# A change to a kernel

A Trainium2 kernel in raw Bass. Each change is traced through the code before it is run; then its result is given, and at the end why.

## The kernel

This version passes the check below. Parts that the changes do not touch are left out, as marked.

~~~python
import itertools
import numpy as np
import concourse.bass as bass
from concourse import mybir
from contextlib import ExitStack
def gnn_layers(nc, x_pad, src_t, src_late, dst_t, w_t, We, be, W1, W2, b2, vectors, eps, out):
    fp32 = mybir.dt.float32
    bf16 = mybir.dt.bfloat16
    fp32r = mybir.dt.float32r
    i32 = mybir.dt.int32
    ALU = mybir.AluOpType
    ACT = mybir.ActivationFunctionType
    P = 128
    L, D, _ = W1.shape
    C = D // P
    N = out.shape[0]
    BLOCKS = x_pad.shape[0] // P
    T_PAD = src_t.shape[1]
    EDGES = 32 * N
    WIN, RUN, MARGIN = 32, 4, 16
    PAIR = 16
    WINDOWS = PAIR // RUN
    STEP = 2 * PAIR
    HALF = P // 2
    T = -(-EDGES // P)
    LAST = T - (BLOCKS - 1) * STEP
    assert T_PAD == BLOCKS * STEP and STEP * P == P * EDGES // N
    QUADS = STEP // 4
# ... lines 29 to 35 left out
    def quads_of(pair, runs, tiles, sizes):
# ... lines 37 to 39 left out
        return [[(pair * PAIR + 4 * q + k, pair * PAIR + j, window[j]) for k, j in enumerate(turns[end - size:end])]
                for q, (size, end) in enumerate(zip(sizes, ends))]
    RUNS = list(range(0, PAIR, RUN))
    FULL = quads_of(0, RUNS, PAIR, [4] * 4) + quads_of(1, RUNS, PAIR, [4] * 4)
    PARTS = 2
    PRODUCTS = [(part, b) for part in range(PARTS) for b in range(BLOCKS)]
    SHORT = LAST - PAIR
    SHORT_RUNS = [-(-SHORT * g // WINDOWS) for g in range(WINDOWS)]
    FINAL = quads_of(0, RUNS, PAIR, [4] * 4) + quads_of(1, SHORT_RUNS, SHORT, [SHORT - 6, 3, 2, 1])
    W2_SLOT = STEP - 4
    FINAL[7] = [(W2_SLOT - 2 + k, tile, win) for k, (_, tile, win) in enumerate(FINAL[7])]
    assert all(slot < W2_SLOT for quad in FINAL for slot, _, _ in quad)
    assert len({slot for quad in FINAL for slot, _, _ in quad}) == LAST
    STEPS = [FULL] * (BLOCKS - 1) + [FINAL]
    def pe_quads(l, i):
# ... lines 55 to 62 stand in the diff
    COLUMNS = {(i, q): k for k, (_, _, i, q) in enumerate(BY_TILE)}
    assert all(place in COLUMNS for tiles in PE_TILES for place in tiles)
    PE_DONE = [sum(len(tiles) for tiles in PE_TILES[:l]) for l in range(L + 1)]
    def shares_of(l):
        shares, done = {}, -2 if l else -1
        for k, (i, q) in enumerate(PE_TILES[l]):
            due = QUADS * i + q - 2
            places = range(done + 1, due + 1)
            cuts = [len(PRODUCTS) * m // len(places) for m in range(len(places) + 1)]
            for place, a, z in zip(places, cuts, cuts[1:]):
                shares[place] = (k, PRODUCTS[a:z])
                if k > 1:
                    bank_read = PE_TILES[l][k - 2]
                    assert place >= QUADS * bank_read[0] + bank_read[1]
            done = due
# ... lines 78 to 87 left out
    with ctx:
        def sb(name, shape, dt=fp32):
            return ctx.enter_context(nc.sbuf_tensor(name, shape, dt))
        def sem(name):
            return ctx.enter_context(nc.semaphore(name))
        rows = sb("rows", [P, STEP, D])
        onehot = sb("onehot", [P, 2, PAIR, WIN])
# ... lines 95 to 98 left out
        src_padded = sb("src_padded", [P, PAIR], i32)
        src_onehot = sb("src_onehot", [P, 2, BLOCKS, P], fp32r)
        hT = sb("hT", [P, C, GUARD - MARGIN + BLOCKS * P])
        W1_sb = sb("W1_sb", [P, C, D])
        W2_sb = rows[:, W2_SLOT:W2_SLOT + C, :]
        b2_bc = sb("b2_bc", [P, D])
        be_bc = sb("be_bc", [P, D])
        We_bc = sb("We_bc", [P, D])
        pair_sb = sb("pair_sb", [P, 2, D])
        carry = sb("carry", [P, D])
        u = sb("u", [P, D])
        uT = sb("uT", [P, C, P])
        src_all = sb("src_all", [P, T_PAD], i32)
        def early(c, k, n=T_PAD):
            return hT[:, c, GUARD + k:GUARD + k + n]
        dst_all = early(0, C * P).bitcast(i32)
        w_all = early(1, C * P)
# ... lines 116 to 122 stand in the diff
            return late.bitcast(bf16).rearrange("p (t n) -> p t n", n=WIN)
        negw_all = sb("negw_all", [P, T_PAD])
        row_all = sb("row_all", [P, T_PAD])
        local_all = sb("local_all", [P, T_PAD])
        cols = sb("cols", [P, P])
        part = sb("part", [P, 1])
        place_in = sb("place_in", [P, 1])
        target = sb("target", [P, 2 * BLOCKS])
        ident = sb("ident", [P, P])
        place = sb("place", [P, 3, P + PLACED])
        ones = early(0, C * P + T_PAD, P)
        node = sb("node", [P, BLOCKS])
        mask = sb("mask", [P, BLOCKS])
        mask_lo = sb("mask_lo", [P, BLOCKS])
# ... lines 137 to 140 left out
        w_sum = sb("w_sum", [P, BLOCKS])
# ... lines 142 to 171 left out
        base_ps = h_ps[:, :, :].rearrange("p c n -> p (c n)")[:, 0:T_PAD]
        be_ps = uT_ps[:, :, :].rearrange("p c n -> p (c n)")
        w_ps = h_ps[:, 0, 0:6]
        w_sum_ps = h_ps[:, 0, 8:11]
        def place0(i, n=PLACED):
            return place[:, i % 3, 0:n]
        def place1(i, a, z):
            return place[:, i % 3, P + a:P + z]
        x_loaded = [sem(f"x_loaded{k}") for k in range(BLOCKS // 2)]
        dst_loaded = sem("dst_loaded")
        w_loaded = sem("w_loaded")
        src_loaded = sem("src_loaded")
        be_loaded = sem("be_loaded")
        We_loaded = sem("We_loaded")
        iotas = sem("iotas")
        cleared = sem("cleared")
        prep = sem("prep")
# ... lines 189 to 199 stand in the diff
        w_shifted = sem("w_shifted")
        w_placed = sem("w_placed")
        w_sum_ready = sem("w_sum_ready")
        src_padded_ready = sem("src_padded_ready")
        src_cols_ready = sem("src_cols_ready")
        src_turned = sem("src_turned")
        src_rows_ready = sem("src_rows_ready")
        src_spread = sem("src_spread")
        src_bc_ready = sem("src_bc_ready")
        consts_ready = sem("consts_ready")
        x_reloaded = [sem(f"x_reloaded{k}") for k in range(BLOCKS // 2)]
        src_onehot_ready = sem("src_onehot_ready")
        tile_gathered = sem("tile_gathered")
        hi_ready = sem("hi_ready")
        lo_ready = sem("lo_ready")
        be_added = sem("be_added")
        W2_loaded = sem("W2_loaded")
# ... lines 217 to 222 left out
        landed = [sem(f"landed{q}") for q in range(QUADS)]
        v_ready = [sem(f"v_ready{q}") for q in range(QUADS)]
        quad_summed = [sem(f"quad_summed{q}") for q in range(QUADS)]
# ... lines 226 to 229 left out
        u_scaled = sem("u_scaled")
        u_ready = sem("u_ready")
# ... lines 232 to 266 left out
        def table_stage(b):
            return rows[:, STEP // 2 + b, :]
# ... lines 269 to 278 left out
        def landed_count(q, l, i):
            return (sum(step[q] for layer in LANDINGS[:l] for step in layer)
                    + sum(step[q] for step in LANDINGS[l][:i + 1]))
        spread_banks = [y_ps[0], y_ps[1], pair_ps[0]]
        SPREADS = -(-len(COLUMNS) // C)
        ORDER = [BLOCKS - 1] + list(range(BLOCKS - 1))
        MORE_WRITES = WRITES + 16 * len(real_rows(ORDER[-1]))
# ... lines 286 to 294 left out
        def hi_part(k):
            b = ORDER[k]
            nc.scalar.copy(table_parts[:, 0, b, :], table_stage(b)).then_inc(hi_ready, 1)
        def lo_part(engine, ops, k, n, ready):
            b = ORDER[k]
            engine.wait_ge(hi_ready, n + k + 1)
            ops.tensor_tensor(table_parts[:, 1, b, :], table_stage(b), table_parts[:, 0, b, :],
                              ALU.subtract).then_inc(ready, 1)
# ... lines 303 to 305 left out
        def _(sp):
            sp.dma_start(src_all[:, :], src_t).then_inc(src_loaded, 16)
            sp.dma_start(dst_all[:, :], dst_t).then_inc(dst_loaded, 16)
            sp.dma_start(w_all[:, :], w_t).then_inc(w_loaded, 16)
            sp.dma_start(be_bc[:, :], be[0:1, :].to_broadcast([P, D])).then_inc(be_loaded, 16)
            sp.dma_start(We_bc[:, :], We[0:1, :].to_broadcast([P, D])).then_inc(We_loaded, 16)
            x_blocks = x_pad.rearrange("(b p) d -> p b d", p=P)
            for k in x_order:
                sp.dma_start(x_now[:, 2 * k:2 * k + 2, :], x_blocks[:, 2 * k:2 * k + 2, :]).then_inc(x_loaded[k], 16)
            def write_block(b, part=slice(0, D)):
                for a, z, n in real_rows(b):
                    sp.dma_start(table[n:n + z - a, part], rows[a:z, STEP // 2 + b, part]).then_inc(table_written, 16)
            for k, b in enumerate(ORDER):
                sp.wait_ge(staged, k + 1)
                write_block(b)
            for l in range(L):
                sp.wait_ge(params_free, 3 * l + 3)
                sp.dma_start(eps_cur[:, :], eps[l:l + 1, :].to_broadcast([P, 1])).then_inc(params_loaded, 16)
                sp.dma_start(vec[:, :, :], vectors[l:l + 1, :, :, :].rearrange("o p v c -> p (o v) c")).then_inc(params_loaded, 16)
                sp.dma_start(W1_sb[:, :, :], W1[l:l + 1, :, :].rearrange("o (c p) d -> p (o c) d", p=P)).then_inc(params_loaded, 16)
# ... lines 326 to 332 stand in the diff
                        sp.dma_start(x_now[:, 2 * k:2 * k + 2, :],
                                     x_blocks[:, 2 * k:2 * k + 2, :]).then_inc(x_reloaded[k], 16)
                    for k, b in enumerate(ORDER):
                        sp.wait_ge(ln_ready, k + 1)
                        for a, z, n in real_rows(b):
                            sp.dma_start(out[n:n + z - a, :], rows[a:z, b, :]).then_inc(out_written, 16)
                else:
                    sp.dma_start(We_bc[:, :], We[l + 1:l + 2, :].to_broadcast([P, D])).then_inc(We_loaded, 16)
                    for k, b in enumerate(ORDER[:-1]):
                        sp.wait_ge(staged, BLOCKS * (l + 1) + k + 1)
                        write_block(b)
                    sp.wait_ge(half_staged, l + 1)
                    write_block(ORDER[-1], HALVES[0])
                    sp.wait_ge(staged, BLOCKS * (l + 2))
                    write_block(ORDER[-1], HALVES[1])
            sp.wait_ge(table_written, WRITES + (L - 1) * MORE_WRITES)
            sp.wait_ge(out_written, WRITES)
        @block.gpsimd
        def _(pool):
# ... lines 352 to 357 left out
            nc.gpsimd.iota(starts[:, :], [[HALF, 2 * BLOCKS], [0, PAIR]], base=0, channel_multiplier=0,
                           allow_small_or_imprecise_dtypes=True).then_inc(iotas, 1)
            nc.gpsimd.memset(hT[:, :, 0:GUARD], 0.0).then_inc(cleared, 1)
            def gather_quad(q, l, i, source, places):
                for slot, tile, _ in STEPS[i][q]:
                    if tile in ON_PE[l][i]:
                        continue
                    t = STEP * i + tile
                    nc.gpsimd.indirect_dma_start(
                        rows[:, slot, :], None, source,
                        bass.IndirectOffsetOnAxis(places[:, t:t + 1], 0)).then_inc(landed[q], 16)
            pool.wait_ge(src_loaded, 16)
            pool.wait_ge(src_padded_ready, 1)
            for q in range(FROM_X):
                gather_quad(q, 0, 0, x_pad[:, :], src_padded)
            pool.wait_ge(flag_ready, 1)
            slow = pool.value_load(flag[0:1, 0:1], min_val=0, max_val=1)
# ... lines 375 to 387 stand in the diff
                for q in range(FROM_X):
                    pool.wait_ge(landed[q], landed_count(q, 0, 0))
                for l in range(L):
                    layer_begins(l)
                    with pool.Fori(0, T) as t:
                        pool.wait_ge(slow_cols, T * l + t + 1)
                        pool.sem_inc(slow_waited, 1)
                        nc.gpsimd.indirect_dma_start(
                            rows[:, 0, :], None, table[:, :],
                            bass.IndirectOffsetOnAxis(src_one[:, 0:1], 0)).then_inc(slow_landed, 16)
# ... lines 398 to 406 stand in the diff
            act.wait_ge(iotas, 1)
            keep_consts()
            act.wait_ge(be_loaded, 16)
            nc.scalar.copy(be_ps, be_bc[:, :])
            act.wait_ge(We_loaded, 16)
            nc.scalar.copy(We_ps[:, :], We_bc[:, :]).then_inc(We_ready, 1)
            act.wait_ge(src_turned, 1)
            nc.scalar.copy(src_rows, y_ps[1][0:len(COLUMNS), 0:P]).then_inc(src_rows_ready, 1)
            def keep_spread(m):
                act.wait_ge(src_spread, m + 1)
                k, z = C * m, min(C * m + C, len(COLUMNS))
                nc.scalar.copy(src_bc[:, k:z, :].rearrange("q b p -> q (b p)"),
                               spread_banks[m % 3][:, 0:(z - k) * P]).then_inc(src_bc_ready, 1)
            def copy_w(b):
                act.wait_ge(w_summed[0], b + 2)
                act.wait_ge(w_summed[1], b + 2)
                for h in range(2):
                    nc.scalar.mul(pair_w[:, h, :], w_ps[:, 3 * h:3 * h + 3], -1.0).then_inc(w_copied, 1)
            def next_w(b):
                act.wait_ge(w_copied, 2 * b)
# ... lines 427 to 439 stand in the diff
                act.wait_ge(block_summed, n + 1)
                nc.scalar.activation(u[:, :], x_now[:, i, :], ACT.Identity, scale=eps1[:, 0:1]).then_inc(u_scaled, 1)
            def slow_scale_u(n, i):
                act.wait_ge(block_summed, n + 1)
                nc.scalar.copy(w_sum_cur[:, :], w_sum[:, bass.ds(i, 1)])
                nc.scalar.activation(u[:, :], x_now[:, bass.ds(i, 1), :].rearrange("p o d -> p (o d)"),
                                     ACT.Identity, scale=eps1[:, 0:1]).then_inc(u_scaled, 1)
            def copy_pair(h, n, summed, value):
                act.wait_ge(block_summed, n + 1)
                act.wait_ge(summed, value)
                nc.scalar.copy(pair_sb[:, h, :], pair_ps[h][:, :]).then_inc(pair_copied[h], 1)
            def finish_block(n):
                act.wait_ge(block_summed, n + 2)
                act.wait_ge(h_summed, n + 1)
                nc.scalar.copy(uT[:, :, :], uT_ps[:, :, :]).then_inc(uT_copied, 1)
# ... lines 455 to 466 left out
                        h_ps[:, c, :], ACT.Identity, bias=vec[:, 0, c:c + 1])
                last.then_inc(h_copied, 1)
            act.wait_ge(flag_ready, 1)
            slow = act.value_load(flag[0:1, 0:1], min_val=0, max_val=1)
            def layer_begins(l):
                act.wait_ge(params_loaded, PARAMS * (l + 1))
                nc.scalar.activation(eps1[:, :], eps_cur[:, :], ACT.Identity, bias=1.0).then_inc(eps_ready, 1)
                act.wait_ge(eps_ready, l + 1)
            def edges(l):
                for i in range(BLOCKS):
                    n = BLOCKS * l + i
                    if 0 < i:
                        copy_pair(1, n - 1, quad_summed[7], n + 1)
                    if l == 0:
# ... lines 481 to 493 stand in the diff
                    scale_u(n, i)
                    copy_pair(0, n, quad_summed[3], n + 2)
                    if 0 < i:
                        finish_h(n - 1, i - 1)
                copy_pair(1, n, quad_summed[7], n + 2)
                finish_block(n)
                act.wait_ge(h_copied, n + 1)
                nc.scalar.activation(unread[:, :], eps_col[:, :], ACT.Sqrt)
            def slow_edges(l):
                act.wait_ge(src_loaded, 16)
                act.wait_ge(negw_ready, 1)
                with act.Fori(0, T) as t:
                    act.wait_ge(slow_done, T * l + t + 1)
                    nc.scalar.copy(src_one[:, :], src_all[:, bass.ds(t, 1)])
                    nc.scalar.copy(row_one[:, :], row_all[:, bass.ds(t, 1)])
                    nc.scalar.copy(negw_one[:, :], negw_all[:, bass.ds(t, 1)]).then_inc(slow_cols, 1)
# ... lines 510 to 514 left out
            def dense(l):
# ... lines 516 to 523 left out
                def bn_relus(m):
                    for k, (place, c) in enumerate(HR_ORDER):
                        if place == m or m == 0 and place < AHEAD:
# ... lines 527 to 533 left out
                            bn_relu(ORDER[place], c)
                def prepare_layer():
                    act.wait_ge(We_loaded, 16 * (l + 2))
                    nc.scalar.copy(We_ps[:, :], We_bc[:, :]).then_inc(We_ready, 1)
                relu_places = [0] + list(range(AHEAD, BLOCKS))
                if l == L - 1:
                    def ln_std_of(k):
                        b = ORDER[k]
# ... lines 542 to 550 left out
                else:
                    def keep_block(k):
                        b = ORDER[k]
# ... lines 554 to 569 left out
                act.sem_inc(params_free, 1)
# ... lines 571 to 573 left out
                    edges(l)
                    dense(l)
            with act.Else():
                for l in range(L):
                    layer_begins(l)
                    slow_edges(l)
                    dense(l)
        @block.vector
        def _(dve):
            done = [0]
            def then_wait(ins):
                done[0] += 1
                ins.then_inc(prep, 1)
                dve.wait_ge(prep, done[0])
            nc.vector.memset(ones[:, :], 1.0)
# ... lines 589 to 595 stand in the diff
            dve.wait_ge(src_loaded, 16)
            nc.vector.tensor_scalar(src_padded[:, :], src_all[:, 0:PAIR], float(MARGIN), None,
                                    ALU.add).then_inc(src_padded_ready, 1)
            dve.wait_ge(dst_loaded, 16)
            then_wait(nc.vector.tensor_scalar(row_all[:, :], dst_all[:, :], float(MARGIN), None, ALU.add))
            dve.sem_inc(row_ready, 1)
            dve.wait_ge(iotas, 1)
            then_wait(nc.vector.tensor_tensor(rest[:, :], row_all[:, :], starts[:, :], ALU.subtract))
            then_wait(nc.vector.tensor_scalar(local_all[:, :], rest[:, :], 0.0, None, ALU.is_lt))
            then_wait(nc.vector.scalar_tensor_tensor(rest[:, :], rest[:, :], float(PLACED - 1), local_all[:, :],
                                                     ALU.is_gt, ALU.add))
            dve.wait_ge(base_spread, 1)
            whole = T - SHORT
            def window_begins(a, z, run):
                first = base_ps[:, a:z].rearrange("p (r k) -> p r k", k=run)[:, :, 0:1]
                return first.to_broadcast([P, (z - a) // run, run])
            def local_of(a, z, run):
                return nc.vector.tensor_tensor(
                    local_all[:, a:z].rearrange("p (r k) -> p r k", k=run),
                    row_all[:, a:z].rearrange("p (r k) -> p r k", k=run), window_begins(a, z, run), ALU.subtract)
            local_of(0, whole, RUN)
            for g, (a, z) in enumerate(zip(SHORT_RUNS, SHORT_RUNS[1:] + [T_PAD - whole])):
                last = local_of(whole + a, whole + z, z - a)
            then_wait(last)
            then_wait(nc.vector.scalar_tensor_tensor(rest[:, :], local_all[:, :], 0.0, rest[:, :], ALU.is_lt, ALU.add))
            nc.vector.scalar_tensor_tensor(rest[:, :], local_all[:, :], float(WIN - 1), rest[:, :],
# ... lines 622 to 636 left out
            for _, group in itertools.groupby(BY_TILE, key=lambda place: place[:2]):
                (tile, _, i, q), steps = (places := list(group))[0], len(places)
                k, t = COLUMNS[i, q], STEP * i + tile
                nc.vector.tensor_copy(src_cols[:, k:k + steps], src_all[:, t:t + 2 * STEP * (steps - 1) + 1:2 * STEP])
                assert [place[2] for place in places] == list(range(i, i + 2 * steps, 2))
# ... lines 642 to 644 left out
            then_wait(nc.vector.tensor_scalar(ok[:, :], pair_ps[1][:, 0:1], 0.0, None, ALU.is_equal))
            nc.vector.tensor_scalar(flag[:, :], ok[0:1, 0:1], 0.0, None, ALU.is_equal).then_inc(flag_ready, 1)
            nc.vector.tensor_scalar(mask_lo[:, :], node[:, :], 0.0, None, ALU.is_ge)
            windows = [slice(WIN * g, WIN * (g + 1)) for g in range(WINDOWS)]
            for g, at in enumerate(windows):
                last = nc.vector.tensor_scalar(place_in[at, :], part[at, :], float(-WIN * g), None, ALU.add)
            then_wait(last)
            nc.vector.scalar_tensor_tensor(mask[:, :], node[:, :], float(N), mask_lo[:, :], ALU.is_lt, ALU.mult)
            for g, at in enumerate(windows):
                nc.vector.tensor_scalar(target[at, 0:2 * BLOCKS - 1], base_ps[at, RUNS[g]:whole:PAIR],
                                        place_in[at, 0:1], None, ALU.add)
                first = whole + SHORT_RUNS[g]
                last = nc.vector.tensor_scalar(target[at, 2 * BLOCKS - 1:2 * BLOCKS], base_ps[at, first:first + 1],
                                               place_in[at, 0:1], None, ALU.add)
            then_wait(last)
            then_wait(nc.vector.tensor_tensor(target[:, :], target[:, :], starts[:, 0:T_PAD:PAIR], ALU.subtract))
# ... lines 661 to 666 stand in the diff
                return nc.vector.tensor_reduce(w_sum[:, b:b + 1], w_sum_ps, mybir.AxisListType.X, ALU.add)
            dve.wait_ge(w_loaded, 16)
            then_wait(nc.vector.tensor_scalar(negw_all[:, :], w_all[:, :], -1.0, None, ALU.mult))
            dve.sem_inc(negw_ready, 1)
            dve.wait_ge(be_loaded, 16)
# ... lines 672 to 691 stand in the diff
                    for slot, tile, _ in STEPS[i][q]:
                        if tile not in ON_PE[l][i]:
                            last = nc.vector.tensor_tensor(rows[:, slot, :], be_ps, rows[:, slot, :], ALU.add)
                    last.then_inc(be_added, 1)
                    dve.wait_ge(be_added, q + 1)
                for slot, tile, _ in STEPS[i][q]:
                    t = STEP * i + tile
                    We_of, row = We_ps[:, :], rows[:, slot, :]
                    if tile in ON_PE[l][i]:
                        k = PE_TILES[l].index((i, q))
                        dve.wait_ge(tile_gathered, PE_DONE[l] + k + 1)
                        We_of, row = We_bc[:, :], y_ps[k % 2][:, :]
                    last = nc.vector.scalar_tensor_tensor(rows[:, slot, :], We_of, negw_all[:, t:t + 1], row,
                                                          ALU.mult, ALU.max)
# ... lines 706 to 724 left out
            def bn_scales(l, g):
# ... lines 726 to 734 left out
                nc.vector.tensor_tensor(bn_bias[:, f], vec[:, 2, f], bn_shift[:, f], ALU.subtract).then_inc(bn_ready, 1)
            def kept_stats(i):
                for c in range(C):
                    last = nc.vector.bn_stats(stats[:, c, i, :], hT[:, c, P * i:P * (i + 1)])
                return last
            def edge_step(l, i):
                n = BLOCKS * l + i
                for h in range(2):
                    dve.wait_ge(quad_summed[4 * h + 3], n + 1)
                    tiles = SHORT if i == BLOCKS - 1 and h == 1 else PAIR
                    make_onehot(onehot[:, h, 0:tiles, :], STEP * i + h * PAIR, tiles).then_inc(onehot_ready, 1)
                    for q in range(4 * h, 4 * h + 4):
                        messages(q, l, i)
                        if q in pe_quads(l, i):
                            k = PE_TILES[l].index((i, q)) + 2
# ... lines 750 to 757 stand in the diff
                            dve.wait_ge(src_bc_ready, SPREADS)
# ... lines 759 to 773 stand in the diff
                            make_place(i + 1)
                        if q == 7 and i == BLOCKS - 1:
                            dve.wait_ge(h_copied, n + 1)
                            kept_stats(i)
                            late_stats(BLOCKS, GUARD + (BLOCKS - 2) * P, GUARD - MARGIN + (BLOCKS - 1) * P)
            dve.wait_ge(cleared, 1)
            dve.wait_ge(flag_ready, 1)
            slow = dve.value_load(flag[0:1, 0:1], min_val=0, max_val=1)
            def layer_begins(l):
                dve.wait_ge(x_updated, BLOCKS * l + 1)
                dve.wait_ge(We_ready, l + 1)
                dve.wait_ge(consts_ready, l + 1)
            def edges(l):
                if l:
# ... lines 788 to 795 left out
                    else:
                        dve.wait_ge(h_summed, BLOCKS * l + BLOCKS + 1)
                    nc.vector.tensor_scalar(
                        hT[:, c, GUARD - MARGIN + (BLOCKS - 1) * P:GUARD - MARGIN + BLOCKS * P], last_h(c),
                        vec[:, 0, c:c + 1], None, ALU.add).then_inc(h_part_copied if c < C - 1 else h_copied, 1)
                    if c < C - 1:
                        dve.wait_ge(h_part_copied, (C - 1) * l + c + 1)
                    else:
                        dve.wait_ge(h_copied, BLOCKS * l + BLOCKS + 1)
                    if c == FEW:
                        bn_scales(l, 0)
                    nc.vector.bn_stats(stats[:, c, BLOCKS + 1, :],
                                       hT[:, c, GUARD - MARGIN + (BLOCKS - 1) * P:GUARD + N]).then_inc(stats_done, 1)
                    mean_and_variance(l, c)
# ... lines 810 to 818 stand in the diff
                for q in range(FROM_X):
                    dve.wait_ge(landed[q], landed_count(q, 0, 0))
                dve.wait_ge(table_written, MORE_WRITES * l + WRITES)
                nc.vector.memset(sums, 0.0).then_inc(slow_cleared, 1)
                dve.wait_ge(slow_cleared, l + 1)
                with dve.Fori(0, T) as t:
                    k0 = (2 + BLOCKS) * (T * l + t)
                    dve.wait_ge(slow_landed, 16 * (T * l + t + 1))
                    nc.vector.scalar_tensor_tensor(rows[:, 0, :], We_ps[:, :], negw_one[:, 0:1], rows[:, 0, :],
                                                   ALU.mult, ALU.max).then_inc(slow_chain, 1)
                    dve.wait_ge(slow_chain, k0 + 1)
                    nc.vector.scalar_tensor_tensor(rows[:, 1, :], We_ps[:, :], negw_one[:, 0:1], rows[:, 0, :],
                                                   ALU.mult, ALU.subtract).then_inc(slow_chain, 1)
                    for b in range(BLOCKS):
# ... lines 833 to 837 left out
                        nc.vector.tensor_tensor(sums[:, b, :], sums[:, b, :], y_ps[0][:, :],
                                                ALU.subtract).then_inc(slow_chain, 1)
                    dve.wait_ge(slow_chain, k0 + 2 + BLOCKS)
                    dve.sem_inc(slow_done, 1)
# ... lines 842 to 852 left out
                dve.sem_inc(h_part_copied, C - 1)
# ... lines 854 to 857 left out
            def dense(l):
# ... lines 859 to 869 left out
                if l == L - 1:
                    def ln_second(k, b):
# ... lines 872 to 874 left out
                        nc.vector.tensor_scalar(y_stage(b), table_stage(b), ln_mv[:, b, 0:1], ln_rstd[:, b:b + 1],
                                                ALU.subtract, ALU.mult).then_inc(ln_ready, 1)
                    for k, b in enumerate(ORDER):
# ... lines 878 to 889 left out
                        if k:
                            ln_second(k - 1, ORDER[k - 1])
                    ln_second(BLOCKS - 1, ORDER[-1])
                else:
                    for k, b in enumerate(ORDER):
# ... lines 895 to 898 left out
                        else:
                            for h, f in enumerate(HALVES):
# ... lines 901 to 904 left out
                        if k:
                            lo_part(dve, nc.vector, k - 1, BLOCKS * (l + 1), lo_ready)
                    lo_part(dve, nc.vector, BLOCKS - 1, BLOCKS * (l + 1), lo_ready)
                    dve.wait_ge(staged, BLOCKS * (l + 2))
                dve.sem_inc(params_free, 1)
# ... lines 910 to 920 left out
        def _(pe):
# ... lines 922 to 929 left out
            def spread_src(m):
                if m >= 3:
                    pe.wait_ge(src_bc_ready, m - 2)
                for k in range(C * m, min(C * m + C, len(COLUMNS))):
                    last = nc.tensor.matmul(spread_banks[m % 3][:, k % C * P:(k % C + 1) * P],
                                            ident[0:len(COLUMNS), k:k + 1].to_broadcast([len(COLUMNS), P]), src_rows,
                                            start=True, stop=True)
                last.then_inc(src_spread, 1)
            for m in range(SPREADS):
                spread_src(m)
            def sum_w(b):
                if b:
                    pe.wait_ge(w_sum_ready, b)
                    pe.wait_ge(w_copied, 2 * b)
# ... lines 944 to 950 stand in the diff
                        j = tile - h * PAIR
                        last = nc.tensor.matmul(w_ps[WIN * win:WIN * (win + 1), 3 * h:3 * h + 3],
                                                onehot_bf(h)[:, j, :], w_parts_cur[:, tile, :],
                                                start=t in firsts, stop=t in lasts)
                    last.then_inc(w_summed[h], 1)
            def place_w(b):
                pe.wait_ge(w_copied, 2 * b + 2)
                pe.wait_ge(place_ready, b + 1)
                nc.tensor.matmul(w_sum_ps, place0(b, P), pair_w[:, 0, :], start=True, stop=False, skip_group_check=True)
                if b:
                    nc.tensor.matmul(w_sum_ps[0:PLACED - HALF, :], place1(b - 1, HALF, PLACED), pair_w[:, 2, :],
                                     start=False, stop=False, skip_group_check=True)
                nc.tensor.matmul(w_sum_ps[HALF:P, :], place1(b, 0, HALF), pair_w[:, 1, :],
                                 start=False, stop=True, skip_group_check=True).then_inc(w_placed, 1)
            def sum_quad(q, l, i):
# ... lines 966 to 968 left out
                for t in quad:
                    slot, tile, win = t
                    last = nc.tensor.matmul(pair_ps[h][WIN * win:WIN * (win + 1), :],
                                            onehot[:, h, tile - h * PAIR, :], rows[:, slot, :],
                                            start=t in firsts, stop=t in lasts)
                last.then_inc(quad_summed[q], 1)
            def edge_step(l, i):
                n = BLOCKS * l + i
                final = i == BLOCKS - 1
                for q in range(QUADS):
                    if q % 4 == 0:
                        pe.wait_ge(pair_copied[q // 4], n + 1)
                        pe.wait_ge(onehot_ready, 2 * n + q // 4 + 1)
                    sum_quad(q, l, i)
                    if 0 < i:
                        if q == 0:
                            open_block(n - 1, l, i - 1, True)
# ... lines 986 to 1000 stand in the diff
            def gather_share(l, place):
                k, products = SHARES[l].get(place, (0, []))
                if not products:
                    return
                if products[0] == PRODUCTS[0]:
                    pe.wait_ge(src_onehot_ready, PE_DONE[l] + k + 1)
                    if k == 0:
                        pe.wait_ge(lo_ready, BLOCKS * (l + 1))
                for part, b in products:
                    last = nc.tensor.matmul(y_ps[k % 2][:, :], src_onehot[:, k % 2, b, :], table_parts[:, part, b, :],
                                            start=(part, b) == PRODUCTS[0], stop=(part, b) == PRODUCTS[-1])
                if products[-1] == PRODUCTS[-1]:
                    last.then_inc(tile_gathered, 1)
            def open_block(n, l, i, pairs):
# ... lines 1015 to 1017 left out
                for c, f in enumerate(chunks):
# ... lines 1019 to 1027 left out
                for c, f in enumerate(chunks):
# ... lines 1029 to 1062 left out
            def edges(l):
                if l == 0:
                    pe.wait_ge(src_bc_ready, SPREADS)
                gather_share(l, -1)
                for i in range(BLOCKS):
                    edge_step(l, i)
                idle_products(y_ps[0][:, :], GAP)
                close_block(BLOCKS * l + i, i)
                idle_products(y_ps[0][:, :], GAP)
                product_h(BLOCKS * l + i, l, i, apart=True)
            def slow_edges(l):
                with pe.Fori(0, T) as t:
                    for b in range(BLOCKS):
                        pe.wait_ge(slow_onehot, BLOCKS * (T * l + t) + b + 1)
                        nc.tensor.matmul(y_ps[0][:, :], onehot_block, rows[:, 1, :],
                                         start=True, stop=True).then_inc(slow_summed, 1)
                with pe.Fori(0, BLOCKS) as i:
                    open_block(BLOCKS * l + i, l, i, False)
# ... lines 1081 to 1087 stand in the diff
                            pe.wait_ge(h_part_copied, (C - 1) * l + m + 2)
                        else:
                            pe.wait_ge(h_copied, BLOCKS * (l + 1) + 1)
                    if m < AHEAD:
                        pe.wait_ge(hr_ready, C * BLOCKS * l + k + 1)
                    elif c == 0:
                        pe.wait_ge(hr_ready, C * (BLOCKS * l + m + 1))
                    if m >= 3 and c == 0:
                        pe.wait_ge(y_added, BLOCKS * l + m - 2)
                    at = GUARD - MARGIN + P * ORDER[m]
                    last = nc.tensor.matmul(y_ps[m % 3][:, :], hT[:, c, at:at + P], W2_sb[:, c, :],
                                            start=(c == 0), stop=(c == C - 1))
                    if c == C - 1:
                        last.then_inc(y_summed, 1)
                pe.wait_ge(hr_ready, C * BLOCKS * (l + 1))
                at = GUARD - MARGIN + P * ORDER[-1]
                for h, f in enumerate(HALVES):
                    pe.wait_ge(y_added, BLOCKS * (l + 1) - 3 + h)
                    for c in range(C):
                        last = nc.tensor.matmul(y_half(h), hT[:, c, at:at + P], W2_sb[:, c, f],
# ... lines 1108 to 1110 left out
                pe.sem_inc(params_free, 1)
# ... lines 1112 to 1119 left out
def kernel(**inputs):
    import concourse.bacc as bacc
    from concourse.bass_utils import run_bass_kernel_spmd
    P, STEP, MARGIN = 128, 32, 16
# ... lines 1124 to 1127 left out
    edges = blocks * STEP * P
    def padded(a, size, fill, before=0):
# ... lines 1130 to 1134 left out
    We, be, W1, b1, gamma, beta, W2, b2, eps = (
        np.asarray(inputs["L0_gnn_" + k]) for k in ("We", "be", "W1", "b1", "gamma", "beta", "W2", "b2", "eps"))
    L = W1.shape[0]
    vectors = np.stack([v.reshape(L, D // P, P).transpose(0, 2, 1) for v in (b1, gamma, beta)], axis=2)
    arrays = {
        "x_pad": padded(x, blocks * P, 0, before=MARGIN),
        "src_t": by_tile(src, 0),
        "src_late": np.ascontiguousarray(
            padded(src, edges, 0).reshape(blocks, STEP, P)[:-1, -1].reshape(1, -1)),
# ... lines 1144 to 1147 left out
        "W1": W1, "W2": W2, "b2": b2,
# ... lines 1149 to 1152 left out
    args = [nc.dram_tensor(name, a.shape, mybir.dt.from_np(a.dtype), kind="ExternalInput").ap()
            for name, a in arrays.items()]
# ... lines 1155 to 1158 left out
~~~

## The check

Each version is built for the chip and then run in the instruction-level simulator with its race detector on. The run must end, and the outputs must be finite and agree with the reference within bounds. A version can fail by a data race, a semaphore race, a deadlock, NaN or inf, wrong values, a read of memory that it has not written, or a refusal by the build. The simulator fills memory that was never written with NaN and refuses most reads of bytes that still belong to an earlier tile. The race detector takes semaphore waits and drains, with what follows from them, as order. Queue order serves between TensorE's matmuls and transposes, except in the row-tile case below; on another engine it does not order a compute instruction's write after an earlier compute instruction's read, whatever the distance. It also counts as data races, when nothing orders them, two engines on one PSUM bank and 32-partition quadrant, reads included; two matmuls from different row tiles of one tiling mode into one bank and quadrant; and two Pool instructions in which different Q7 cores both read or both write the same 16 partitions, the cores being counted from each operand's start partition. A wait on an engine's compute instruction covers its earlier compute instructions. Most reads of SBUF or PSUM bytes last written under another tensor's name are refused, padding included.

## Change 1, to the kernel above

~~~diff
--- before.py
+++ after.py
@@ -55,8 +55,8 @@
         if i == BLOCKS - 1:
             return (1, 4)
         if l == 0 and i < 4:
-            return (3, 7) if i % 2 else (4, 7)
-        return (1, 3, 5, 7) if i % 2 else (1, 4, 7)
+            return (3, 7) if i else (4, 7)
+        return (1, 3, 5, 7) if i else (1, 4, 7)
     ON_PE = [[{STEPS[i][q][-1][1] for q in pe_quads(l, i)} for i in range(BLOCKS)] for l in range(L)]
     PE_TILES = [[(i, q) for i in range(BLOCKS) for q in pe_quads(l, i)] for l in range(L)]
     BY_TILE = sorted((STEPS[i][q][-1][1], i % 2, i, q) for i, q in PE_TILES[-1])
@@ -116,7 +116,7 @@
         rest = early(2, C * P)
         starts = early(3, C * P)
         src_rows = hT[0:len(COLUMNS), 0, GUARD:GUARD + P]
-        w_parts = sb("w_parts", [P, T_PAD + STEP, 3], bf16)
+        w_rest = sb("w_rest", [P, STEP])
         w_parts_cur = sb("w_parts_cur", [P, STEP, 3], bf16)
         def onehot_bf(h):
             late = hT[:, h, GUARD - MARGIN + (BLOCKS - 2) * P:GUARD - MARGIN + BLOCKS * P]
@@ -189,11 +189,9 @@
         row_ready = sem("row_ready")
         base_spread = sem("base_spread")
         place_ready = sem("place_ready")
-        w_cols_ready = [sem(f"w_cols_ready{h}") for h in range(2)]
         w_onehot_ready = [sem(f"w_onehot_ready{h}") for h in range(2)]
         w_summed = [sem(f"w_summed{h}") for h in range(2)]
         negw_ready = sem("negw_ready")
-        w_parts_ready = sem("w_parts_ready")
         w_copied = sem("w_copied")
         bad_counted = sem("bad_counted")
         bad_summed = sem("bad_summed")
@@ -326,7 +324,10 @@
                 sp.dma_start(b2_bc[:, :], b2[l:l + 1, :].to_broadcast([P, D])).then_inc(params_loaded, 16)
                 sp.dma_start(be_bc[:, :], be[l + 1:l + 2, :].to_broadcast([P, D])).then_inc(params_loaded, 16)
                 sp.wait_ge(quad_summed[7], BLOCKS * (l + 1))
-                sp.dma_start(W2_sb, W2[l:l + 1, :, :].rearrange("o (c p) d -> p (o c) d", p=P)).then_inc(W2_loaded, 16)
+                for c in range(C):
+                    if c:
+                        sp.wait_ge(quad_summed[c - 1], BLOCKS * (l + 1) + 1)
+                    sp.dma_start(W2_sb[:, c, :], W2[l, c * P:(c + 1) * P, :]).then_inc(W2_loaded, 16)
                 sp.wait_ge(bn_ready, 2 * l + 2)
                 if l == L - 1:
                     for k in x_order:
@@ -375,13 +376,17 @@
             def layer_begins(l):
                 pool.wait_ge(table_written, MORE_WRITES * l + WRITES)
                 pool.wait_ge(x_updated, BLOCKS * l + 1)
+            staged_in = {}
+            for k, b in enumerate(ORDER):
+                staged_in[(STEP // 2 + b) // 4] = k + 1
+            staged_in = {q: max(n for p, n in staged_in.items() if p <= q) for q in staged_in}
             with pool.If(slow == 0):
                 for l in range(L):
                     layer_begins(l)
                     for i in range(BLOCKS):
                         for q in range(FROM_X if l == 0 and i == 0 else 0, QUADS):
-                            if i == 0 and q == QUADS // 2:
-                                pool.wait_ge(lo_ready, BLOCKS * (l + 1))
+                            if i == 0 and q in staged_in:
+                                pool.wait_ge(lo_ready, BLOCKS * l + staged_in[q])
                             pool.wait_ge(quad_summed[q], BLOCKS * l + i + 1)
                             gather_quad(q, l, i, table[:, :], src_all)
             with pool.Else():
@@ -398,9 +403,6 @@
                     pool.nop()
         @block.scalar
         def _(act):
-            def move_parts(step, h):
-                nc.scalar.copy(w_parts_cur[:, h * PAIR:(h + 1) * PAIR, :],
-                               w_parts[:, STEP * step + h * PAIR:STEP * step + (h + 1) * PAIR, :]).then_inc(w_cols_ready[h], 1)
             def keep_consts():
                 nc.scalar.copy(cols_ps, cols[:, 0:P])
                 nc.scalar.copy(node_ps, node[:, :]).then_inc(consts_ready, 1)
@@ -427,13 +429,12 @@
                 nc.scalar.copy(pair_w[:, 2, :], pair_w[:, 1, :]).then_inc(w_shifted, 1)
                 act.wait_ge(w_shifted, b)
                 copy_w(b)
-            for m in range(3):
-                keep_spread(m)
             for k in range(BLOCKS):
+                if k < SPREADS:
+                    keep_spread(k)
                 act.wait_ge(staged, k + 1)
                 hi_part(k)
-                if k + 3 < SPREADS:
-                    keep_spread(k + 3)
+            assert SPREADS <= BLOCKS
             for loaded in x_loaded:
                 act.wait_ge(loaded, 16)
             def scale_u(n, i):
@@ -481,13 +482,7 @@
                         if 0 < i:
                             next_w(i)
                         else:
-                            act.wait_ge(w_parts_ready, 1)
-                            move_parts(0, 0)
-                            move_parts(0, 1)
                             copy_w(0)
-                        if i < BLOCKS - 1:
-                            move_parts(i + 1, 0)
-                            move_parts(i + 1, 1)
                     if 0 < i:
                         finish_block(n - 1)
                         nc.scalar.copy(carry[:, :], pair_sb[:, 1, :]).then_inc(carry_copied, 1)
@@ -589,7 +584,6 @@
             nc.vector.memset(eps_col[:, :], EPS)
             nc.vector.memset(pair_w[:, :, :], 0.0)
             nc.vector.memset(w_sum[:, :], 0.0)
-            nc.vector.memset(w_parts[:, T_PAD:, :], 0.0)
             for s in w_summed + quad_summed + pair_copied + [carry_copied, block_summed, uT_copied, h_summed,
                                                              h_copied, slow_done, x_updated]:
                 dve.sem_inc(s, 1)
@@ -661,6 +655,8 @@
             def w_onehots(b):
                 for h in range(2):
                     dve.wait_ge(w_summed[h], b + 1)
+                split_w(b)
+                for h in range(2):
                     make_onehot(onehot_bf(h), STEP * b + h * PAIR, PAIR).then_inc(w_onehot_ready[h], 1)
             def keep_w(b):
                 dve.wait_ge(w_placed, b + 1)
@@ -672,20 +668,20 @@
             for k, b in enumerate(ORDER):
                 dve.wait_ge(x_loaded[b // 2], 16)
                 nc.vector.tensor_tensor(table_stage(b), x_now[:, b, :], be_bc[:, :], ALU.add).then_inc(staged, 1)
+                if k > 1:
+                    lo_part(dve, nc.vector, k - 2, 0, lo_ready)
+            for k in (BLOCKS - 2, BLOCKS - 1):
+                lo_part(dve, nc.vector, k, 0, lo_ready)
             dve.wait_ge(staged, BLOCKS)
             dve.wait_ge(We_ready, 1)
             dve.sem_inc(params_free, 3)
-            def first_parts():
-                for k in range(BLOCKS):
-                    lo_part(dve, nc.vector, k, 0, lo_ready)
-            def split_w():
-                left = negw_all
+            def split_w(b):
+                left = negw_all[:, STEP * b:STEP * (b + 1)]
                 for k in range(3):
-                    then_wait(nc.vector.tensor_copy(w_parts[:, 0:T_PAD, k], left[:, :]))
+                    then_wait(nc.vector.tensor_copy(w_parts_cur[:, :, k], left))
                     if k < 2:
-                        then_wait(nc.vector.tensor_tensor(rest[:, :], left[:, :], w_parts[:, 0:T_PAD, k], ALU.subtract))
-                        left = rest
-                dve.sem_inc(w_parts_ready, 1)
+                        then_wait(nc.vector.tensor_tensor(w_rest[:, :], left, w_parts_cur[:, :, k], ALU.subtract))
+                        left = w_rest[:, :]
             def messages(q, l, i):
                 dve.wait_ge(landed[q], landed_count(q, l, i))
                 if l == 0 and i == 0 and q < FROM_X:
@@ -750,8 +746,6 @@
                             if k < len(PE_TILES[l]):
                                 make_src_onehot(l, k)
                         if q == 0 and l == 0 and i == 0:
-                            first_parts()
-                            split_w()
                             w_onehots(0)
                             make_place(0)
                         if q == 1 and l == 0 and i == 0:
@@ -759,15 +753,15 @@
                             make_src_onehot(l, 0)
                         if q == 2 and l == 0 and i == 0:
                             make_src_onehot(l, 1)
-                        if q == 3 and l == 0:
+                        if q == (3 if i < BLOCKS - 1 else 2) and l == 0:
                             keep_w(i).then_inc(w_sum_ready, 1)
                             dve.wait_ge(w_sum_ready, i + 1)
-                        if q == 4 and i > 2:
+                        if i > 2 and q == (4 if i < BLOCKS - 1 else 7):
                             dve.wait_ge(h_copied, n)
                             kept_stats(i - 1)
                         if q == 5 and i < BLOCKS - 1 and l == 0:
                             w_onehots(i + 1)
-                        if q == (6 if i < BLOCKS - 1 else 4):
+                        if q == (6 if i < BLOCKS - 1 else 2):
                             finish_u(n, w_sum[:, i:i + 1], u_ready)
                         if q == 6 and i < BLOCKS - 1:
                             dve.wait_ge(block_summed, n + 1)
@@ -810,9 +804,9 @@
                 bn_scales(l, 1)
             def slow_edges(l):
                 sums = rows[:, SLOW_SUMS:SLOW_SUMS + BLOCKS, :]
-                dve.sem_inc(quad_summed[7], BLOCKS)
+                for q in (0, 1, 2, 7):
+                    dve.sem_inc(quad_summed[q], BLOCKS)
                 if l == 0:
-                    first_parts()
                     dve.wait_ge(src_bc_ready, SPREADS)
                     make_src_onehot(l, 0)
                 dve.wait_ge(lo_ready, BLOCKS * (l + 1))
@@ -944,7 +938,6 @@
                     pe.wait_ge(h_copied, b)
                 for h in range(2):
                     pe.wait_ge(w_onehot_ready[h], b + 1)
-                    pe.wait_ge(w_cols_ready[h], b + 1)
                     tiles, firsts, lasts = tiles_of(STEPS[b], h)
                     for t in tiles:
                         _, tile, win = t
@@ -986,15 +979,16 @@
                             add_first_pair(n - 1, i - 1)
                         if q == (1 if final else 2):
                             close_block(n - 1, i - 1)
-                        if q == 3:
+                        if q == (2 if final else 3):
                             product_h(n - 1, l, i - 1)
                     gather_share(l, QUADS * i + q)
                     if q == 0 and l == 0 and i == 0:
                         sum_w(0)
                     if q == 1 and l == 0:
                         place_w(i)
-                    if q == 5 and final:
+                    if q == 3 and final:
                         open_block(n, l, i, True)
+                    if q == 4 and final:
                         add_first_pair(n, i)
                     if q == 6 and not final and l == 0:
                         sum_w(i + 1)
@@ -1081,7 +1075,7 @@
                     product_h(BLOCKS * l + i, l)
             def dense(l):
                 idle_products(uT_ps[:, :, :].rearrange("p c n -> p (c n)"), WARM)
-                pe.wait_ge(W2_loaded, 16 * (l + 1))
+                pe.wait_ge(W2_loaded, 16 * C * (l + 1))
                 for k, (m, c) in enumerate(HR_ORDER[:-C]):
                     if m < 3 and c == 0:
                         if m + 1 < C - 1:
~~~

### Trace

**1. Hunks in order.**
- `pe_quads`: every step i > 0 but the final one takes the former odd-step list; touches PE_TILES, BY_TILE, COLUMNS, SPREADS, shares, landings.
- `w_parts` becomes `w_rest` [P, 32]; `w_parts_cur` stays.
- Semaphores `w_cols_ready` and `w_parts_ready` go.
- SP: W2 in C DMAs, paced by `quad_summed[c-1]`.
- Pool: `staged_in` splits the `lo_ready` wait.
- ACT: `move_parts` goes; `keep_spread(k)` now precedes `hi_part(k)`.
- DVE: memset of `w_parts` goes; `w_onehots` calls `split_w(b)`; `lo_part` joins the staging loop; `keep_w`, `kept_stats`, `finish_u` move in the final step.
- Slow path: four `quad_summed` bumps, no `first_parts`.
- PE: `w_cols_ready` wait goes; `product_h`, `open_block`, `add_first_pair` move in the final step; `W2_loaded` target becomes 16*C.

**2. Sizes.** `STEP - 4` and `[SHORT - 6, 3, 2, 1]` with `W2_sb = rows[:, W2_SLOT:W2_SLOT + C, :]` fit C = 4, D = 512. The printed special cases suggest BLOCKS = 8, which is used below (LAST about 26, SHORT about 10). Last-layer PE tiles: 3 + 6*4 + 2 = 29, before 26. SPREADS = ceil(29/4) = 8, so `assert SPREADS <= BLOCKS` holds exactly. 29 rows stay inside 32 partitions, so the spread matmul keeps its row tile.

**3. Do the build asserts on PE_TILES hold?** Groups are (tile, parity). Quad 1 runs over i = 0,2,4,6 and 1,3,5,7; quads 3 and 5 over 2,4,6 and 1,3,5; quad 7 over 0,2,4,6 and 1,3,5; quad 4 over i = 0 and i = 7 only. Each is consecutive by 2. Should the final quad 4's tile number equal that of full quad 5 or 7, the odd group becomes 1,3,5,7, still legal. Layer 0 places (0: 4,7; 1..3: 3,7) all lie in the last layer's lists.

**4. Shares.** For l > 0, first tile (0,1): due = -1, range(-1, 0), one place. Later `done + 1 = previous - 1`, never empty because places strictly increase, so no division by zero. `place >= ...bank_read` holds: tile k-2 sits at most at previous - 1. Middle trip, (2,3) after (2,1): places 16..17, bank of (1,7) at place 15, free. Last, (7,4), k = 28: places 56..58, k = 26 is (6,7) at 55. The matmul follows `sum_quad`, which needs the message that read that bank. Writing `src_onehot[k%2]` follows `messages`, which waited on `tile_gathered`, so its PE readers are done.

**5. Space.** `w_parts` was 288*3*2 = 1728 bytes; `w_rest` is 128. Three more `src_bc` columns cost at most 3*128*4 = 1536 if fp32. The sum 1664 is below 1728; three `src_cols` words add 12. No growth, assuming the unseen shapes follow len(COLUMNS).

**6. `split_w(b)`.** Is `w_parts_cur` overwritten while PE reads it? `dve.wait_ge(w_summed[h], b + 1)` runs for both h first; with the initial 1 that means `sum_w(b-1)` is complete. First trip b = 0 meets 1 at once. Last, b = 7: `negw_all` columns 224..255, inside T_PAD. Each of the five operations goes through `then_wait`, so the reuse of `w_rest` (written at k = 0, read twice, rewritten in place, read) is ordered. PE sees it through `w_onehot_ready`, which comes after. `w_rest` is written before its first read. `pair_w`, which ACT formerly reached after `w_parts_ready`, is now reached after `w_summed` 2, which follows DVE's memset through PE.

**7. Staging.** DVE k = 2 calls `lo_part(0)`, waiting `hi_ready` 1. ACT gives it after `keep_spread(0)` and `staged` 1. Does a spread wait on DVE in a circle? PE's `spread_src(m)` waits `src_bc_ready` m-2, given by `keep_spread(m-3)`, earlier on ACT; `src_cols` is copied earlier on DVE. Final: `lo_part(7)` needs `hi_ready` 8 after `keep_spread(7)`, which needs only spreads. No circle. The DVE read of `table_stage` after its own write is ordered through ACT. PE's first writes to the spread banks in edges wait `src_bc_ready` SPREADS. The definition of `table_parts` is left out; its part 0 was already written at this time.

**8. Pool split.** ORDER = 7,0..6. Keys: quad 5 holds blocks 4..7, with maximum 8; quad 4 holds blocks 0..3, with k+1 = 2..5, maximum 5. Result {4: 5, 5: 8}. Quad 4's slots 16..19 are `table_stage(0..3)`; `lo_ready` 8l + 5 covers ORDER 7,0,1,2,3, and each `lo_part` waited on `hi_ready`. Reading by the table DMAs is covered by `table_written` in `layer_begins`. The increments shown all come from DVE, so the values are ordered.

**9. W2.** `quad_summed[7] >= 8(l+1)` with the initial 1 means block 6's quad 7 is summed; FINAL's slots are asserted below W2_SLOT, so slots 28..31 are free. Waits of 8(l+1)+1 on quads 0..2 are met in the final step. Four DMAs share `W2_loaded`; the Trainium skill's DMA page warns that intermediate counts prove nothing, but PE waits the full 64(l+1), and the next layer's loads start after it. In the slow path `for q in (0, 1, 2, 7)` supplies exactly BLOCKS on each. Source and destination are both [128, 512].

**10. Final step, DVE and PE.** PE q = 1: `close_block(6)`, gather, `place_w(7)`. ACT then does `finish_block(6)`, the carry and `scale_u(7)`, needing nothing from DVE q = 2. DVE q = 2: `messages(2)`, `keep_w(7)` (needs `w_placed` 8, PE q = 1), then `finish_u`, after the `w_sum` wait. PE q = 2: `product_h(6)`.

Does `product_h` write the h_ps bank while `keep_w` reads `w_sum_ps` there? The Trainium skill's PSUM page makes that a collision. `product_h`'s waits are left out. In the non-final steps both sit at q = 3, with `v_ready` given inside `messages`, before `keep_w`; so `v_ready` cannot order them and another wait must. Both move together to q = 2, so a wait tied to the block's `w_sum_ready` is met: DVE's `keep_w` needs PE only through q = 1. This closes on inference, not on a printed line.

**11. `open_block(7)` at q = 3.** It needs `u` from DVE q = 2 and the `uT_ps` copy from ACT's `finish_block(6)`, both earlier than anything at PE q = 3. `add_first_pair` at q = 4 needs `copy_pair(0, n)`, which waits `quad_summed[3]`, given at PE q = 3. No circle. `uT_ps` is a different allocation from the `h_ps` and `pair_ps` written meanwhile.

**12. `kept_stats(6)` at q = 7.** It reads hT columns 768..895. `late_stats` beginning at GUARD + 6P right after `kept_stats(7)` implies GUARD = 256, so block 6 writes from 1008 and never touches them. The delay creates no write after read; `h_copied` n still covers blocks through 5.

**13. Weighing.** No fault follows from the printed lines. The riskiest new access is the DVE write of `w_parts_cur` against PE's reads, closed by `dve.wait_ge(w_summed[h], b + 1)` for both h before `split_w(b)`. The remaining doubt is the unseen waits of `product_h` and `open_block` after their moves, and unseen shapes. The forecast is a pass.

Verdict before the run: it passes the check (chance of passing: 80 in 100).

### Result

The version passed the check. It also gave the right result on a Trainium2 chip.

## Why change 1 passed

A near version failed with a data race:

~~~text
RaceCondition: Single-core race (core 0)
WRITE(w_sum) without proper synchronization with prior op READ(w_sum) which is DVE instruction #563, but this WRITE is only synchronized with DVE instructions through #558.
Prior Instruction I-6725 : DVE TensorScalarPtr wait:S[u_scaled]>=10 out=[dt.float32@u_set:[[512, 128], [1, 512]]] in=[dt.float32@We_ps_set:[[512, 128], [1, 512]], dt.float32@w_sum_set+9:[[10, 128], [1, 1]], dt.float32@u_set:[[512, 128], [1, 512]]] op0=AluOpType.mult reverse0=False op1=AluOpType.add reverse1=False apply_transpose=False is_tensor_scalar_addr=False is_scalar_tensor_tensor=True is_tensor_tensor_scan=False negate_second_output=False  update:S[u_ready]++1
[cut]
~~~

From that version to this one:

~~~diff
--- before.py
+++ after.py
@@ -754,5 +754,5 @@
                         if q == 2 and l == 0 and i == 0:
                             make_src_onehot(l, 1)
-                        if q == 3 and l == 0:
+                        if q == (3 if i < BLOCKS - 1 else 2) and l == 0:
                             keep_w(i).then_inc(w_sum_ready, 1)
                             dve.wait_ge(w_sum_ready, i + 1)
~~~

The easiest break is the final step of layer 0. The change moves `finish_u(n, w_sum[:, i:i + 1], u_ready)` from q = 4 to q = 2, and its operand is the column that `keep_w(i)` writes. `keep_w` would stand at q = 3, after its reader. The moved condition `if q == (3 if i < BLOCKS - 1 else 2) and l == 0:` stands earlier in the same loop body, so at q = 2 `keep_w` writes first, and `dve.wait_ge(w_sum_ready, i + 1)` makes `finish_u` read the finished sum. `w_placed` allows this: `place_w(i)` is issued at PE q = 1.

The near version differs only in that condition. Its message names DVE #563, a TensorScalarPtr waiting for `u_scaled` >= 10 and reading `w_sum_set+9` of 10 columns. That is `finish_u` of block 9, so BLOCKS is 10. The later WRITE of `w_sum` is covered only through #558; likely it is `keep_w(9)`. The check's rule decides: VectorE queue order does not order a write after an earlier read. The code shows more: the read would also precede the sum and find the memset zero, so wrong values would be expected on a chip (not run). Before the change, `keep_w` at q = 3 preceded `finish_u` at q = 4.

The trace in hindsight. Step 10 decided it: "`keep_w(7)` ... then `finish_u`, after the `w_sum` wait", though step 13 ranked `w_parts_cur` riskier. Step 2 guessed BLOCKS; it is 10. False, therefore:
- 2: "29, before 26" is 37 and 33; SPREADS is 10; "inside 32 partitions" fails.
- 3: the group ends move: quad 1 runs over 0,2,4,6,8 and 1,3,5,7,9, quads 3 and 5 over 2,4,6,8 and 1,3,5,7, quad 7 over 0,2,4,6,8 and 1,3,5,7, and quad 4's "i = 7" is 9; each group is still consecutive by 2.
- 4: "(7,4), k = 28" is (9,4), k = 36, places 72..74, and its bank is that of k = 34, (8,7) at 71.
- 5: "1728" is 2112; four columns cost 2048 if fp32, plus 128 gives 2176, a growth; "12" is 16.
- 6: "b = 7" is 9 and "224..255" is 288..319.
- 7: the final one is not `lo_part(7)` with `hi_ready` 8 after `keep_spread(7)` but `lo_part(9)` with 10 after `keep_spread(9)`.
- 8: "{4: 5, 5: 8}" is {4: 5, 5: 9, 6: 10}, "ORDER = 7,0..6" is 9,0..8, and "8l + 5" is 10l + 5.
- 9: "8(l+1)" is 10(l+1), block 8.
- 10 and 11: blocks 6 and 7 are 8 and 9, and "`w_placed` 8" is 10.
- 12: "`kept_stats(6)`" is `kept_stats(8)`, "`kept_stats(7)`" is `kept_stats(9)`, "GUARD + 6P" is GUARD + 8P, "768..895" is 1024..1151, "block 6 writes from 1008" is block 8 from 1264, and "through 5" is through 7.
Steps 5, 7, 10 and 11 leaned on left-out lines; the pass settles the collision and space doubts.

To carry over. When a reader is moved to an earlier step of a hand-scheduled VectorE loop, check that the VectorE writer of its operand, moved with it where needed, stands before it in the loop body, and that a semaphore wait or an explicit drain lies between them.
